# A change to a kernel

A Trainium2 kernel in raw Bass. Each change is traced through the code before it is run; then its result is given, and at the end why.

## The inputs

From the reference program:

~~~python
kernel_name = 'mk_adj_resnorm_d4_adj_r2_0f46ea'
~~~

The reference program's inputs, by name, type and shape:

~~~text
x: float32 [32, 256, 128]
adj: float32 [256, 256]
L0_gnn_bias_in: float32 [256, 128]
L0_gnn_bias_out: float32 [256, 128]
L0_gnn_gate_w_in: float32 [128, 1]
L0_gnn_gate_b_in: float32 [256, 1]
L0_gnn_gate_w_out: float32 [128, 1]
L0_gnn_gate_b_out: float32 [256, 1]
L0_gnn_loop_gate: float32 [128, 1]
L1_gnn_W1: float32 [256, 128]
L1_gnn_b1: float32 [256]
L1_gnn_g1: float32 [256]
L1_gnn_be1: float32 [256]
L1_gnn_W2: float32 [128, 256]
L1_gnn_b2: float32 [128]
L1_gnn_g2: float32 [128]
L1_gnn_be2: float32 [128]
L2_gnn_W: float32 [128, 128]
L2_gnn_a: float32 [256, 1]
L3_gnn_Wg0: float32 [128, 128]
L3_gnn_bg0: float32 [128]
L3_gnn_Wg1: float32 [128, 128]
L3_gnn_bg1: float32 [128]
L3_gnn_Wih: float32 [4, 512, 128]
L3_gnn_Whh: float32 [4, 512, 128]
L3_gnn_bih: float32 [4, 512]
L3_gnn_bhh: float32 [4, 512]
~~~

## The kernel

This version passes the check below. Parts that the changes do not touch are left out, as marked.

~~~python
from collections import namedtuple
from contextlib import ExitStack
import concourse.bass as bass
import numpy as np
from concourse import mybir
from concourse.alu_op_type import AluOpType as ALU
F32 = mybir.dt.float32
ACT = mybir.ActivationFunctionType
AX = mybir.AxisListType
P = 128
BATCH, NODES, FEAT = 32, 256, 128
NC = NODES // P
GB = 4
GROUPS = BATCH // GB
TILES = NC * GB
COLS = GB * NODES
HID = 256
HC = HID // P
BANK = 512
SKIPS = 4
NX = 4
EPS = 1e-5
SLOPE = 0.2
MASKED = -1e30
STEPS = [(1, 0, 0, NODES // 2), (1, 0, NODES // 2, NODES // 2)]
for _p in range(2, SKIPS + 1):
    STEPS += [(_p, _s, 0, NODES // _p) for _s in range(_p)]
NSTEP = len(STEPS)
I, F, G, O = range(4)
# ... lines 30 to 35 left out
NGATE = len(GATE_AT)
FORGETS = [sum(STEPS[j][1] > 0 for j in range(k)) for k in range(NSTEP + 1)]
LAST_BEFORE = {p: max(k for k in range(NSTEP) if STEPS[k][0] < p) for p in range(2, SKIPS + 1)}
EARLY = {}
_at = 0
for _name, _n in (("GW", 4), ("GBI", NC * GB * 4), ("BIO", 2 * NC * P)):
# ... lines 42 to 44 left out
LATER = {}
_at = 0
for _name, _n in (("bih", 16), ("bhh", 16), ("b1", 2), ("g1", 2), ("be1", 2), ("b2", 1), ("g2", 1), ("be2", 1),
                  ("AR", P + 1), ("WTR", P), ("W1T", HID), ("W2T", HC * P), ("WX", P + 1), ("WG", 2 * P), ("BG1", P), ("bg0", 1)):
# ... lines 49 to 51 left out
Front = namedtuple("Front", "PA PB AB X2 X2T MS E1 E2 WH Z Z2 kk1 kk2 MX ZM MM EB S4 RD")
def build(nc, x, xt, adj, early_in, later_in, lstm_w, out):
    ctx = ExitStack()
    with ctx:
        def sb(name, shape):
            return ctx.enter_context(nc.sbuf_tensor(name, [P] + shape, F32))
        def sem(name):
            return ctx.enter_context(nc.semaphore(name))
        def reach(eng, s, n):
            if isinstance(n, int) and n <= 0:
                return
            eng.wait_ge(s, n)
        X1 = sb("X1", [GROUPS, TILES * P])
        HB = sb("HB", [HC, GROUPS * COLS])
        O2T = HB[:, 0, :]
        late = HB[:, 1, :].rearrange("p (k n) -> p k n", k=4)
        MS, E1, E2 = (late[:, k, :].rearrange("p (t n) -> p t n", n=NODES) for k in range(3))
        HS = late[:, 3, 0:2 * BANK].rearrange("p (k n) -> p k n", k=2)
        ZF = late[:, 3, 2 * BANK:4 * BANK]
        AN = late[:, 0, 0:BANK].rearrange("p (c n) -> p c n", c=NC)
        DGS = late[:, 2, 0:P]
        four = sb("four", [NX, TILES * P])
        XIN = four
        Z2 = four[:, 0]
        OUT = four[:, 2:4]
        one_a = sb("one_a", [COLS])
        one_b = sb("one_b", [COLS])
        AG = S0T = one_b
        one_c = sb("one_c", [COLS])
        U = one_c
        one_d = sb("one_d", [COLS])
        H0T = one_d
        V = [one_d, one_a]
        Z = sb("Z", [TILES * P])
# ... lines 86 to 91 stand in the diff
        raw_f = raw[:]
        XT = raw[:].rearrange("p (k r) n -> p k (r n)", k=NX)
        TG = [raw_f[:, q, :] for q in range(4)]
        TC, CA, CF, CELL = (raw_f[:, 4 + q, :] for q in range(4))
        WT = sb("WT", [2, SKIPS * 4, P])
        ident = sb("ident", [P])
        AD = sb("AD", [2, NC, NODES])
        ADJ, ADJT = AD[:, 0], AD[:, 1]
        AHT = sb("AHT", [NC, NODES])
        SUMS = sb("SUMS", [NODES])
        ones = sb("ones", [P])
        NEG = sb("NEG", [NC, NODES])
        early = sb("early", [NEARLY])
        later = sb("later", [NLATER])
        def first(name):
            at, n = EARLY[name]
            return early[:, at:at + n]
        def rest(name):
            at, n = LATER[name]
            return later[:, at:at + n]
        GW = first("GW")
        GBI = first("GBI")
        BIO = first("BIO").rearrange("p (k c d) -> p k c d", k=2, c=NC)
        AR, WTR, W1T, WX = rest("AR"), rest("WTR"), rest("W1T"), rest("WX")
        W2T = rest("W2T").rearrange("p (c d) -> p c d", c=HC)
        WG = rest("WG").rearrange("p (k d) -> p k d", k=2)
        BG1 = rest("BG1")
        WA2 = sb("WA2", [P])
        BL = sb("BL", [SKIPS, 4])
        deg = sb("deg", [4, NC])
        dinv = sb("dinv", [NC])
        pw = sb("pw", [8])
        GZ = sb("GZ", [TILES, 4])
        GT = sb("GT", [TILES, 4])
        GG = [sb(f"GG{k}", [TILES, 4]) for k in range(2)]
        GS = [sb(f"GS{k}", [TILES]) for k in range(2)]
        ST1 = sb("ST1", [HC, GROUPS * 2, 6])
        ST2 = sb("ST2", [GROUPS * 2, 6])
        BN = sb("BN", [8, HC])
        BNM = sb("BNM", [HC, 2])
# ... lines 132 to 140 left out
        PA = ctx.enter_context(nc.psum_tensor("PA", [P, 2 * BANK], F32))
        PB = ctx.enter_context(nc.psum_tensor("PB", [P, 2 * BANK], F32))
        QQ = ctx.enter_context(nc.psum_tensor("QQ", [P, 4 * BANK], F32))
        Q = [QQ[:, k * BANK:(k + 1) * BANK] for k in range(4)]
        def banks(a, b):
            return [b[:, 0:BANK], b[:, BANK:], a[:, 0:BANK], a[:, BANK:]]
        def tiles(buf, n):
            return buf.rearrange("p (t n) -> p t n", n=n)
        QA, QB = QQ[:, 0:2 * BANK], QQ[:, 2 * BANK:]
        spare = raw[:].rearrange("p k n -> p (k n)")
        flat = four[:].rearrange("p k n -> p (k n)")
        fronts = [
            Front(PA, PB, banks(PA, PB), X2, one_a, MS, E1, E2, WH, Z, Z2, 0, 1, MX[0], ZM[0], MM[0], EB[0], S4[0], RD[0]),
            Front(QA, QB, banks(QA, QB), spare[:, 0:COLS], one_c, tiles(spare[:, COLS:3 * COLS], NODES),
                  tiles(late[:, 3, :], NODES), tiles(HT[:].rearrange("p k n -> p (k n)"), NODES),
                  tiles(flat[:, 2 * COLS:2 * COLS + TILES * (P + 2)], P + 2), four[:, 1], four[:, 1], 2, 2,
# ... lines 157 to 159 left out
        def before(g):
            return 0 if g == 1 else g
        (adj_in, early_ok, later_ok, lstm_in, sent0, sent1,
         ident0, ident_ok, exponent_ok, zero_ok, masks_ok) = (sem(n) for n in (
             "adj_in", "early_ok", "later_ok", "lstm_in", "sent0", "sent1", "ident0", "ident_ok", "exponent_ok", "zero_ok", "masks_ok"))
        x_in = [sem(f"x_in{k}") for k in range(NX)]
        xt_in = [sem(f"xt_in{k}") for k in range(NX)]
        sent = [sent0, sent1]
        setup_pe, setup_dve, setup_step, deg_ok, dinv_ok = (
# ... lines 169 to 176 stand in the diff
        bn_step, bn_var, bn_rstd, bn_ok = (sem(n) for n in ("bn_step", "bn_var", "bn_rstd", "bn_ok"))
        act_ok, out2_ps, out2_ok, out2_st = (sem(n) for n in ("act_ok", "out2_ps", "out2_ok", "out2_st"))
        (yt_ok, y_ps, z1_ok, x2t_ps, x2t_ok, s2_ps, wh_ps, wh_ok, max_ok, s4_ok, eb_a, eb_b, eb_ok, lin_ok, exps_ok,
         e_ok, et_ps, pt_ok, att_ps, rd_ok, z2_ok, sp_ps, sp_ok, y0_ps, y0_ok, h0_ok, y1_ps,
         y1_ok, h1_ps, h1_ok, ht_ps, zf_ok) = (sem(n) for n in (
             "yt_ok", "y_ps", "z1_ok", "x2t_ps", "x2t_ok", "s2_ps", "wh_ps", "wh_ok", "max_ok", "s4_ok", "eb_a",
             "eb_b", "eb_ok", "lin_ok", "exps_ok", "e_ok", "et_ps", "pt_ok", "att_ps", "rd_ok", "z2_ok", "sp_ps",
             "sp_ok", "y0_ps", "y0_ok", "h0_ok", "y1_ps", "y1_ok", "h1_ps", "h1_ok", "ht_ps",
             "zf_ok"))
        g_ps, g_ok, ca_ok, cf_ok, cell_ok, tc_ok, h_ok = (
            sem(n) for n in ("g_ps", "g_ok", "ca_ok", "cf_ok", "cell_ok", "tc_ok", "h_ok"))
        def tile(buf, c, b):
            t = c * GB + b
            return buf[:, t * P:(t + 1) * P]
        def tile_of(buf, g, c, b):
            at = (c * GB + b) * P
            return buf[:, g, at:at + P]
        def turned(buf, c, b):
            at = b * NODES + c * P
            return buf[:, at:at + P]
        ORDER = [(c, b) for c in range(NC) for b in range(GB)]
        def col(name, k=0, n=1):
            at = LATER[name][0] + k
            return later[:, at:at + n]
        def steps_view(buf, k):
            nw = STEPS[k][3]
            return buf[:, 0:nw * GB].rearrange("p (w b) -> p w b", b=GB)
# ... lines 204 to 207 left out
        def by_batch(buf):
            return buf.rearrange("p (n b) -> p b n", b=GB)
# ... lines 210 to 212 left out
        def upto(n):
            return min(n, GROUPS)
        def slots(slot):
            for s in range(2, GROUPS + 3):
                slot(s, s % 2, s < GROUPS, 1 <= s < GROUPS + 1, 2 <= s < GROUPS + 2, s >= 3)
        block = ctx.enter_context(nc.Block())
        @block.sync
        def _(sp):
            def load_xt(g):
                sp.dma_start(XT[:, g % NX], xt[g]).then_inc(xt_in[g % NX], 16)
            def load_x(g):
                sp.dma_start(XIN[:, g % NX], x[g]).then_inc(x_in[g % NX], 16)
            sp.dma_start(early[:], early_in).then_inc(early_ok, 16)
            load_xt(0)
# ... lines 227 to 234 stand in the diff
            for g in range(NX, GROUPS):
                sp.wait_ge(gate_ps, g - NX + 1)
                load_xt(g)
                sp.wait_ge(mix3, g - NX + 1)
                load_x(g)
            sp.dma_start(WT[:], lstm_w).then_inc(lstm_in, 16)
            def store(g, par):
                sp.wait_ge(ln[3]["out"], TILES * (g + 1))
                sp.dma_start(out[g], OUT[:, par]).then_inc(sent[par], 16)
            with sp.Fori(0, GROUPS // 2) as i:
                for par in range(2):
                    store(i * 2 + par, par)
            for par in range(2):
                sp.wait_ge(sent[par], 16 * GROUPS // 2)
        @block.gpsimd
        def _(pool):
            pool.memset(ident[:], 0.0).then_inc(ident0, 1)
            pool.wait_ge(ident0, 1)
            pool.affine_select(out=ident[:], in_=ident[:], compare_op=ALU.not_equal, fill=1.0, base=0,
# ... lines 254 to 296 stand in the diff
                pool.tensor_tensor(BN[:, 1 + 3 * k, 0:n], BN[:, 3 * k, 0:n], pw[:, 0:n], ALU.pow).then_inc(bn_rstd, 1)
            pool.wait_ge(yt_ok, 1)
            def scaled(g):
                if g >= GROUPS:
                    return
                o2 = O2T[:, g * COLS:(g + 1) * COLS]
                pool.tensor_scalar(o2, o2, BN[:, 4, 0:1], BN[:, 5, 0:1], ALU.mult, ALU.add).then_inc(yt_ok, 1)
            def tail(g, par):
                rstd(3, 2, g)
                pool.wait_ge(ln[3]["rstd"], g + 1)
                reach(pool, sent[par], (g - par) * 8)
                for t in range(TILES):
                    pool.tensor_scalar(OUT[:, par, t * P:(t + 1) * P], ZF[:, t * P:(t + 1) * P], MEAN[2][:, t:t + 1],
                                       RSD[2][:, t:t + 1], ALU.add, ALU.mult).then_inc(ln[3]["out"], 1)
            def weights(g):
                f = front(g)
                for b in range(GB):
                    pool.wait_ge(lin_ok, GB * g + b + 1)
                    reach(pool, et_ps, GB * before(g))
                    pool.tensor_tensor(f.E1[:, b:TILES:GB], f.E2[:, b:TILES:GB], f.MS[:, 2 * b:2 * b + 2], ALU.add).then_inc(e_ok, 1)
            def slot(s, par, A, B, L, T):
                if A:
                    rstd(1, 0, s)
                if T:
                    tail(s - 3, 1 - par)
                if A:
                    weights(s)
                    scaled(s + 2)
                    rstd(2, 1, s)
            scaled(1)
            rstd(1, 0, 0)
            rstd(1, 2, 1)
            scaled(2)
            scaled(3)
            weights(0)
            weights(1)
            rstd(2, 1, 0)
            rstd(2, 2, 1)
# ... lines 335 to 353 stand in the diff
                    pe.wait_ge(early_ok, 16)
                reach(pe, gate_z, g)
                for c, b in ORDER:
                    at = (c * GB + b) * 4
                    mm = pe.matmul(Q[3][:, at:at + 4], turned(XT[:, g % NX], c, b), GW, start=True, stop=True)
                mm.then_inc(gate_ps, 1)
            def neighbours(g):
                pe.wait_ge(x_in[g % NX], 16 * (g // NX + 1))
                reach(pe, mix1, TILES * g)
                for n in range(NC):
                    for m in range(NC):
                        mm = pe.matmul(PB[:, n * BANK:(n + 1) * BANK], ADJT[:, m, n * P:(n + 1) * P],
# ... lines 366 to 376 stand in the diff
                mm.then_inc(agg1_ps, 1)
            def widen(g):
                pe.wait_ge(agg1_ok, g + 1)
                for r in range(4):
# ... lines 381 to 393 stand in the diff
                    neighbours(g)
                spread(g - 1)
                if g + 2 < GROUPS:
                    gates(g + 2)
# ... lines 398 to 405 stand in the diff
                                       start=(h == 0), stop=(h == HC - 1))
                    mm.then_inc(out2_ps, 1)
            for g in range(GROUPS):
                output1(g)
            def a_residual(g):
                pe.wait_ge(yt_ok, g + 1)
                reach(pe, z2_ok, TILES * before(g))
                for c, b in ORDER:
                    at = g * COLS + b * NODES + c * P
                    mm = pe.transpose(tile(front(g).PA, c, b), O2T[:, at:at + P], ident[:])
                mm.then_inc(y_ps, 1)
            def a_turn(g):
                pe.wait_ge(ln[1]["out"], TILES * (g + 1))
                reach(pe, sp_ok, before(g))
                for c, b in ORDER:
                    mm = pe.transpose(turned(front(g).PA, c, b), tile(front(g).X2, c, b), ident[:])
                mm.then_inc(x2t_ps, 1)
            def a_scores(g):
                pe.wait_ge(x2t_ok, g + 1)
                reach(pe, y0_ok, before(g))
                f = front(g)
                for q in range(2):
                    mm = pe.matmul(f.PB[:, q * BANK:(q + 1) * BANK], WA2[:], f.X2T[:, q * BANK:(q + 1) * BANK],
                                   start=True, stop=True)
                mm.then_inc(s2_ps, 1)
            def a_project(g, c):
                if c:
                    pe.wait_ge(wh_ok, NC * g + c)
                for b in range(GB):
                    mm = pe.matmul(front(g).PA[:, b * NODES:b * NODES + P + 1], turned(front(g).X2T, c, b), WX, start=True, stop=True)
                mm.then_inc(wh_ps, 1)
            def a_turn_e(g):
                f = front(g)
                for b in range(GB):
                    pe.wait_ge(exps_ok, GB * g + b + 1)
                    if b == 0:
                        pe.wait_ge(max_ok, TILES * (g + 1))
                        reach(pe, y1_ok, before(g))
                    if b == 2:
                        pe.wait_ge(wh_ok, NC * (g + 1))
                        reach(pe, h1_ok, before(g))
                    for c in range(NC):
                        for m in range(NC):
                            at = m * NODES + c * P
                            mm = pe.transpose(f.AB[b][:, at:at + P], f.E1[:, c * GB + b, m * P:(m + 1) * P], ident[:])
                    mm.then_inc(et_ps, 1)
            def a_attend(g, batches):
                f = front(g)
                for b in batches:
                    pe.wait_ge(pt_ok, GB * g + b + 1)
                    for c in range(NC):
                        for m in range(NC):
                            mm = pe.matmul(f.AB[b][:, c * NODES:c * NODES + P + 2],
# ... lines 459 to 461 left out
            def a_spread0(g):
                pe.wait_ge(ln[2]["out"], TILES * (g + 1))
                pe.wait_ge(z1_ok, upto(g + 2))
                for b in range(GB):
                    for m in range(NC):
                        mm = pe.matmul(PA[:, b * NODES:(b + 1) * NODES], tile_of(X1, g, m, b), ADJT[:, m, :],
# ... lines 468 to 513 left out
            def t_turn(g, par):
                pe.wait_ge(h_ok, NSTEP * (g + 1))
                pe.wait_ge(z2_ok, upto(g + 3) * TILES)
                reach(pe, y1_ok, upto(g + 2)) if g + 3 >= GROUPS else None
                for c, b in ORDER:
                    mm = pe.transpose(tile(PB, c, b), by_batch(HT[:, par])[:, b, c * P:(c + 1) * P], ident[:])
# ... lines 520 to 568 left out
            a_turn_e(1)
            a_spread0(0)
            a_weigh0(0)
            a_attend(1, range(GB))
            a_weigh1(0)
            a_spread1(0)
            pe.wait_ge(lstm_in, 16)
            slots(slot)
        @block.scalar
# ... lines 578 to 584 stand in the diff
                act.wait_ge(gate_z, g + 1)
                act.activation(GT[:], GZ[:], ACT.Tanh, scale=0.5).then_inc(gate_t, 1)
            def loops(g):
                act.wait_ge(gate_g, g + 1)
                reach(act, both_ok, g)
                act.wait_ge(x_in[g % NX], 16 * (g // NX + 1))
                for c, b in ORDER:
# ... lines 592 to 597 stand in the diff
                act.activation(AG[:], PA[:], ACT.Copy).then_inc(agg1_ok, 1)
                for r in range(4):
# ... lines 600 to 622 stand in the diff
                act.activation(front(g).X2T[:], front(g).PA[:], ACT.Copy).then_inc(x2t_ok, 1)
            def a_projected(g, c):
                act.wait_ge(wh_ps, NC * g + c + 1)
                reach(act, att_ps, GB * before(g))
                reach(act, eb_ok, before(g))
                act.activation(front(g).WH[:, c * GB:(c + 1) * GB, 0:P + 1],
                               front(g).PA[:].rearrange("p (b n) -> p b n", b=GB)[:, :, 0:P + 1], ACT.Copy).then_inc(wh_ok, 1)
            def a_lin(g, batches):
                act.wait_ge(s4_ok, g + 1)
                act.wait_ge(max_ok, TILES * (g + 1))
                reach(act, e_ok, GB * before(g))
                f = front(g)
                for b in batches:
                    for c in range(NC):
                        t = c * GB + b
                        e = act.activation(f.E2[:, t], f.MS[:, 2 * b + c], ACT.Relu, bias=f.S4[:, t:t + 1], scale=4.0)
                    e.then_inc(lin_ok, 1)
            def a_exps(g, batches):
                act.wait_ge(eb_ok, g + 1)
                f = front(g)
                for b in batches:
                    act.wait_ge(e_ok, GB * g + b + 1)
                    for c in range(NC):
                        t = c * GB + b
                        e = act.activation(f.E1[:, t], f.E1[:, t], ACT.Exp, bias=f.EB[:, t:t + 1], scale=SLOPE)
                    e.then_inc(exps_ok, 1)
            def a_spread(g):
                act.wait_ge(sp_ps, g + 1)
                reach(act, y0_ps, g)
                act.activation(S0T[:], PA[:], ACT.Copy).then_inc(sp_ok, 1)
# ... lines 653 to 655 left out
            def lstm(g, k):
# ... lines 657 to 659 left out
                for q in gates_of(k):
                    act.wait_ge(g_ps, NGATE * g + GATE_AT[k, q] + 1)
                    reach(act, h_ok, j)
                    act.activation(TG[q][:, 0:n], Q[q][:, 0:n], ACT.Tanh, scale=0.5 if q == G else 0.25,
                                   bias=BL[:, p - 1, q:q + 1]).then_inc(g_ok, 1)
                act.wait_ge(cell_ok, j + 1)
                act.activation(TC[:, 0:n], CELL[:, 0:n], ACT.Tanh, scale=0.5).then_inc(tc_ok, 1)
            def slot(s, par, A, B, L, T):
# ... lines 668 to 670 left out
                norm_apply(2, front(s - 1).kk2, front(s - 1).Z2, X1[:, s - 1], s - 1) if B else None
# ... lines 672 to 692 left out
            norm_apply(1, 0, Z, X2, 0)
            a_turned(0)
            norm_apply(1, 2, front(1).Z, front(1).X2, 1)
# ... lines 696 to 704 left out
            norm_apply(2, 1, Z2, X1[:, 0], 0)
# ... lines 706 to 709 left out
        def _(dve):
            count = [0]
            def done(ins):
                count[0] += 1
                ins.then_inc(setup_step, 1)
                dve.wait_ge(setup_step, count[0])
            def gate_sum(g):
                dve.wait_ge(gate_ps, g + 1)
                if g == 0:
                    dve.wait_ge(early_ok, 16)
                reach(dve, gate_t, g)
                dve.tensor_tensor(GZ[:].rearrange("p t q -> p (t q)"), Q[3][:, 0:TILES * 4],
                                  GBI, ALU.add).then_inc(gate_z, 1)
# ... lines 723 to 728 stand in the diff
                dve.tensor_tensor(GS[g % 2][:], GG[g % 2][:, :, 0], GG[g % 2][:, :, 1], ALU.add).then_inc(gate_s, 1)
            dve.memset(WH[:], 1.0).then_inc(zero_ok, 1)
# ... lines 731 to 736 stand in the diff
                s = slice(c * P, (c + 1) * P)
                done(dve.tensor_tensor_reduce(DGS, ADJ[:, c, s], ident[:], 1.0, 0.0, ALU.mult, ALU.add, deg[:, 2, c:c + 1]))
            done(dve.tensor_reduce(deg[:, 0, :], ADJ, AX.X, ALU.add))
            done(dve.tensor_reduce(deg[:, 1, :], ADJT, AX.X, ALU.add))
            dve.tensor_tensor(deg[:, 0, :], deg[:, 0, :], deg[:, 1, :], ALU.add).then_inc(deg_ok, 1)
# ... lines 742 to 754 stand in the diff
                if c == 0:
                    done(diag)
# ... lines 757 to 773 stand in the diff
                dve.wait_ge(ln[k]["stats"], TILES * (g + 1))
                dve.tensor_tensor(SUM[kk][:], STL[kk][:, :, 1:3], STL[kk][:, :, 4:6], ALU.add).then_inc(ln[k]["sum"], 1)
                dve.tensor_tensor(DIF[kk][:], STL[kk][:, :, 1], STL[kk][:, :, 4], ALU.subtract).then_inc(ln[k]["dif"], 1)
                dve.wait_ge(ln[k]["dif"], g + 1)
                dve.tensor_tensor(SQD[kk][:], DIF[kk][:], DIF[kk][:], ALU.mult).then_inc(ln[k]["sqd"], 1)
                dve.wait_ge(ln[k]["sum"], g + 1)
                dve.tensor_scalar(MEAN[kk][:], SUM[kk][:, :, 0], -0.5, None, ALU.mult).then_inc(ln[k]["mean"], 1)
                dve.wait_ge(ln[k]["sqd"], g + 1)
                dve.scalar_tensor_tensor(out=SQD[kk][:], in0=SQD[kk][:], scalar=P / 4.0, in1=SUM[kk][:, :, 1],
                                         op0=ALU.mult, op1=ALU.add).then_inc(ln[k]["m2"], 1)
                dve.wait_ge(ln[k]["m2"], g + 1)
                dve.tensor_scalar(VAR[kk][:], SQD[kk][:], 1.0 / P, EPS, ALU.mult, ALU.add).then_inc(ln[k]["var"], 1)
            def norm_apply(k, kk, z, to, g):
                dve.wait_ge(ln[k]["rstd"], g + 1)
                for t in range(TILES):
# ... lines 789 to 822 stand in the diff
                step[0] += 1
                ins.then_inc(bn_step, 1)
                dve.wait_ge(bn_step, step[0])
            def batch_norm(k, stats, n, bias, gamma, beta):
                var, rs, sh = BN[:, 3 * k, 0:n], BN[:, 3 * k + 1, 0:n], BN[:, 3 * k + 2, 0:n]
# ... lines 828 to 835 stand in the diff
                then(dve.tensor_tensor(sh, sh, rs, ALU.mult))
                dve.tensor_tensor(sh, sh, beta, ALU.add).then_inc(bn_ok, 1)
            dve.wait_ge(hid_st, 4 * GROUPS)
            batch_norm(0, [ST1[:, h].rearrange("p a s -> p (a s)") for h in range(HC)], HC,
                       col("b1", 0, 2), col("g1", 0, 2), col("be1", 0, 2))
            for g in range(GROUPS):
                for q in range(2):
# ... lines 843 to 849 stand in the diff
            o2 = O2T[:, 0:COLS]
            dve.tensor_scalar(o2, o2, BN[:, 4, 0:1], BN[:, 5, 0:1], ALU.mult, ALU.add).then_inc(yt_ok, 1)
            def a_sum1(g):
                dve.wait_ge(y_ps, g + 1)
                f = front(g)
                dve.tensor_tensor(f.Z[:], f.PA[:], X1[:, g, :], ALU.add).then_inc(z1_ok, 1)
                dve.wait_ge(z1_ok, g + 1)
                norm_stats(1, f.kk1, f.Z, g)
            def a_max(g):
                dve.wait_ge(s2_ps, g + 1)
                reach(dve, att_ps, GB * before(g))
                f = front(g)
                for b in range(GB):
                    for c in range(NC):
                        t = c * GB + b
                        dve.tensor_tensor_reduce(f.MS[:, 2 * b + c], f.PB[:, b * NODES:(b + 1) * NODES], NEG[:, c], 1.0, -3e38,
                                                 ALU.add, ALU.max, f.MX[:, t:t + 1]).then_inc(max_ok, 1)
            def a_bias(g):
# ... lines 868 to 871 left out
                reach(dve, lin_ok, GB * before(g))
                dve.tensor_scalar(f.S4[:], s1, 4.0, None, ALU.mult).then_inc(s4_ok, 1)
                dve.tensor_tensor(f.ZM[:], f.MX[:], s1, ALU.add).then_inc(eb_a, 1)
                dve.wait_ge(eb_a, g + 1)
                dve.scalar_tensor_tensor(out=f.MM[:], in0=f.ZM[:], scalar=SLOPE, in1=f.ZM[:], op0=ALU.mult, op1=ALU.max).then_inc(eb_b, 1)
                dve.wait_ge(eb_b, g + 1)
                reach(dve, exps_ok, GB * before(g))
                dve.scalar_tensor_tensor(out=f.EB[:], in0=s1, scalar=SLOPE, in1=f.MM[:], op0=ALU.mult,
# ... lines 880 to 885 left out
            def a_sum2(g):
                f = front(g)
                for b in range(GB):
# ... lines 889 to 891 left out
                    for c in range(NC):
                        dve.scalar_tensor_tensor(out=tile(f.Z2, c, b), in0=f.AB[b][:, c * NODES:c * NODES + P],
                                                 scalar=f.RD[:, 2 * b + c:2 * b + c + 1], in1=tile(f.X2, c, b),
                                                 op0=ALU.mult, op1=ALU.add).then_inc(z2_ok, 1)
            def a_norm2(g):
                dve.wait_ge(z2_ok, TILES * (g + 1))
                norm_stats(2, front(g).kk2, front(g).Z2, g)
            def a_biased0(g):
                dve.wait_ge(y0_ps, g + 1)
                reach(dve, y1_ps, g)
                dve.scalar_tensor_tensor(out=H0T[:].rearrange("p (b n) -> p b n", b=GB),
                                         in0=SUMS[:].unsqueeze(1).broadcast_to([P, GB, NODES]), scalar=rest("bg0"),
                                         in1=PB[:].rearrange("p (b n) -> p b n", b=GB),
                                         op0=ALU.mult, op1=ALU.add).then_inc(y0_ok, 1)
            def a_biased1(g):
                dve.wait_ge(y1_ps, g + 1)
                reach(dve, h1_ps, g)
                dve.tensor_tensor(Y[:].rearrange("p (t d) -> p t d", d=P), PB[:].rearrange("p (t d) -> p t d", d=P),
                                  BG1.unsqueeze(1).broadcast_to([P, TILES, P]), ALU.add).then_inc(y1_ok, 1)
            def a_hidden(g, par):
                dve.wait_ge(h1_ps, g + 1)
                reach(dve, ht_ps, g - 1)
                dve.tensor_scalar(by_batch(HT[:, par]), PA[:].rearrange("p (b n) -> p b n", b=GB), 0.0, 2.0,
                                  ALU.max, ALU.mult).then_inc(h1_ok, 1)
            def lstm(g, par, k):
# ... lines 917 to 919 left out
                gate = NGATE * g
                dve.wait_ge(g_ok, gate + GATE_AT[k, G] + 1)
                target = CELL if s == 0 else CA
                reach(dve, tc_ok, j) if s == 0 else None
                dve.scalar_tensor_tensor(out=target[:, 0:n], in0=TG[I][:, 0:n], scalar=1.0, in1=TG[G][:, 0:n],
                                         op0=ALU.add, op1=ALU.mult).then_inc(cell_ok if s == 0 else ca_ok, 1)
                if s > 0:
                    f = FORGETS[NSTEP] * g + FORGETS[k] + 1
                    dve.wait_ge(g_ok, gate + GATE_AT[k, F] + 1)
                    dve.wait_ge(cell_ok, j)
                    dve.scalar_tensor_tensor(out=CF[:, 0:n], in0=TG[F][:, 0:n], scalar=1.0, in1=CELL[:, 0:n],
                                             op0=ALU.add, op1=ALU.mult).then_inc(cf_ok, 1)
                    dve.wait_ge(ca_ok, f)
                    dve.wait_ge(cf_ok, f)
                    dve.scalar_tensor_tensor(out=CELL[:, 0:n], in0=CF[:, 0:n], scalar=0.5, in1=CA[:, 0:n],
                                             op0=ALU.mult, op1=ALU.add).then_inc(cell_ok, 1)
                dve.wait_ge(g_ok, gate + GATE_AT[k, O] + 1)
# ... lines 937 to 941 left out
                dve.scalar_tensor_tensor(out=to, in0=steps_view(TG[O], k), scalar=1.0, in1=steps_view(TC, k),
                                         op0=ALU.add, op1=ALU.mult).then_inc(h_ok, 1)
            def t_sum(g):
                dve.wait_ge(ht_ps, g + 1)
                reach(dve, ln[3]["out"], TILES * g)
                dve.scalar_tensor_tensor(out=ZF[:], in0=PB[:], scalar=0.5, in1=X1[:, g, :], op0=ALU.mult,
                                         op1=ALU.add).then_inc(zf_ok, 1)
# ... lines 949 to 1036 left out
~~~

## The check

Each version is built for the chip and then run in the instruction-level simulator with its race detector on. The run must end, and the outputs must be finite and agree with the reference within bounds. A version can fail by a data race, a semaphore race, a deadlock, NaN or inf, wrong values, a read of memory that it has not written, or a refusal by the build. The simulator fills memory that was never written with NaN and refuses most reads of bytes that still belong to an earlier tile.

## Change 1, to the kernel above

~~~diff
--- before.py
+++ after.py
@@ -86,6 +86,7 @@
         X2 = sb("X2", [TILES * P])
         Y = sb("Y", [TILES * P])
         V2 = Y
+        ZS = [Z, X2]
         WH = sb("WH", [TILES, P + 2])
         HT = sb("HT", [2, COLS])
         raw = sb("raw", [8, BANK])
@@ -169,8 +170,8 @@
             sem(n) for n in ("setup_pe", "setup_dve", "setup_step", "deg_ok", "dinv_ok"))
         gate_ps, gate_z, gate_t, gate_g, gate_s = (
             sem(n) for n in ("gate_ps", "gate_z", "gate_t", "gate_g", "gate_s"))
-        agg0_ps, loop_ok, bias_a, bias_b, bias_ok, both_ok, mix1, mix3 = (
-            sem(n) for n in ("agg0_ps", "loop_ok", "bias_a", "bias_b", "bias_ok", "both_ok", "mix1", "mix3"))
+        agg0_ps, loop_ok, bias_a, bias_b, bias_ok, both_ok, mix1, mix2, mix3, norm_ok = (
+            sem(n) for n in ("agg0_ps", "loop_ok", "bias_a", "bias_b", "bias_ok", "both_ok", "mix1", "mix2", "mix3", "norm_ok"))
         ln = [{s: sem(f"ln{k}_{s}") for s in ("stats", "sum", "dif", "sqd", "mean", "m2", "var", "rstd", "off", "out")} for k in range(4)]
         agg1_ps, agg1_ok, hid_ps, hid_ok, hid_st = (
             sem(n) for n in ("agg1_ps", "agg1_ok", "hid_ps", "hid_ok", "hid_st"))
@@ -227,8 +228,8 @@
             sp.dma_start(AD[:], adj).then_inc(adj_in, 16)
             load_x(0)
             load_xt(1)
+            load_x(1)
             sp.dma_start(later[:], later_in).then_inc(later_ok, 16)
-            load_x(1)
             for g in range(2, NX):
                 load_xt(g)
                 load_x(g)
@@ -254,43 +255,58 @@
                                pattern=[[-1, P]], channel_multiplier=1).then_inc(ident_ok, 1)
             pool.memset(pw[:], -0.5).then_inc(exponent_ok, 1)
             pool.wait_ge(exponent_ok, 1)
-            pool.wait_ge(deg_ok, 2)
-            pool.tensor_tensor(dinv[:], deg[:, 3, :], pw[:, 0:NC], ALU.pow).then_inc(dinv_ok, 1)
             def rstd(k, kk, g):
                 pool.wait_ge(ln[k]["var"], g + 1)
                 pool.tensor_tensor(RSD[kk][:], VAR[kk][:], pw[:], ALU.pow).then_inc(ln[k]["rstd"], 1)
                 if k in (0, 2) or (k == 1 and g < 2):
                     pool.wait_ge(ln[k]["mean"], g + 1)
                     pool.wait_ge(ln[k]["rstd"], g + 1)
-                    reach(pool, ln[k]["out"], TILES * g)
+                    reach(pool, ln[k]["out"], TILES * (g - 1 if k == 0 else g))
                     pool.tensor_tensor(OFF[kk][:], MEAN[kk][:], RSD[kk][:], ALU.mult).then_inc(ln[k]["off"], 1)
+            def wide(k):
+                return BIO[:, k].unsqueeze(2).broadcast_to([P, NC, GB, P])
+            def gate(g, k):
+                return GG[g % 2][:, :, k:k + 1].rearrange("p (c b) q -> p c b q", c=NC).broadcast_to([P, NC, GB, P])
+            def by_tile(buf):
+                return buf.rearrange("p (c b d) -> p c b d", c=NC, b=GB)
+            def two_terms(g):
+                pool.wait_ge(gate_g, g + 1)
+                reach(pool, mix2, g)
+                pool.tensor_tensor(by_tile(V2[:]), wide(1), gate(g, 1), ALU.mult).then_inc(bias_a, 1)
+                pool.wait_ge(x_in[g % NX], 16)
+                pool.tensor_tensor(by_tile(U[:]), by_tile(XIN[:, g % NX]), gate(g, 2), ALU.mult).then_inc(bias_b, 1)
+            def sum_two(g):
+                pool.wait_ge(bias_a, g + 1)
+                pool.wait_ge(bias_b, g + 1)
+                pool.tensor_tensor(V2[:], V2[:], U[:], ALU.add).then_inc(both_ok, 1)
             def biases(g):
-                def wide(k):
-                    return BIO[:, k].unsqueeze(2).broadcast_to([P, NC, GB, P])
-                def gate(k):
-                    return GG[g % 2][:, :, k:k + 1].rearrange("p (c b) q -> p c b q", c=NC).broadcast_to([P, NC, GB, P])
                 pool.wait_ge(gate_g, g + 1)
-                reach(pool, mix1, TILES * (g - 1))
-                v = V[g % 2][:].rearrange("p (c b d) -> p c b d", c=NC, b=GB)
-                v2 = V2[:].rearrange("p (c b d) -> p c b d", c=NC, b=GB)
-                pool.tensor_tensor(v, wide(0), gate(0), ALU.mult).then_inc(bias_a, 1)
-                pool.tensor_tensor(v2, wide(1), gate(1), ALU.mult).then_inc(bias_b, 1)
+                pool.wait_ge(mix1, TILES * (g - 1))
+                pool.tensor_tensor(by_tile(V[g % 2][:]), wide(0), gate(g, 0), ALU.mult).then_inc(bias_a, 1)
+                pool.wait_ge(mix2, 2)
+                pool.tensor_tensor(by_tile(V2[:]), wide(1), gate(g, 1), ALU.mult).then_inc(bias_b, 1)
                 pool.wait_ge(bias_a, g + 1)
                 pool.wait_ge(bias_b, g + 1)
                 pool.tensor_tensor(V[g % 2][:], V[g % 2][:], V2[:], ALU.add).then_inc(bias_ok, 1)
             def with_loop(g):
-                pool.wait_ge(bias_ok, g + 1)
+                pool.wait_ge(bias_ok, g - 1)
                 pool.wait_ge(loop_ok, TILES * (g + 1))
                 pool.tensor_tensor(V[g % 2][:], V[g % 2][:], U[:], ALU.add).then_inc(both_ok, 1)
             pool.wait_ge(early_ok, 16)
-            biases(0)
-            with_loop(0)
-            for g in range(GROUPS):
-                if g + 1 < GROUPS:
-                    biases(g + 1)
-                rstd(0, 0, g)
+            two_terms(0)
+            pool.wait_ge(deg_ok, 2)
+            pool.tensor_tensor(dinv[:], deg[:, 3, :], pw[:, 0:NC], ALU.pow).then_inc(dinv_ok, 1)
+            sum_two(0)
+            two_terms(1)
+            rstd(0, 0, 0)
+            sum_two(1)
+            biases(2)
+            for g in range(1, GROUPS):
+                rstd(0, g % 2, g)
                 if g + 1 < GROUPS:
                     with_loop(g + 1)
+                if g + 2 < GROUPS:
+                    biases(g + 2)
             for k in range(2):
                 pool.wait_ge(bn_var, k + 1)
                 n = HC if k == 0 else 1
@@ -335,19 +351,19 @@
             slots(slot)
         @block.tensor
         def _(pe):
-            def setup():
+            def turn_adj():
                 pe.wait_ge(ident_ok, 1)
                 pe.wait_ge(zero_ok, 2)
                 for m in range(NC):
                     pe.matmul(Q[1][:, 0:NODES], ones[:], ADJT[:, m, :], start=(m == 0), stop=(m == NC - 1))
-                pe.wait_ge(later_ok, 16)
-                pe.matmul(Q[2][:, 0:P + 1], WTR, AR, start=True, stop=True).then_inc(setup_pe, 1)
                 pe.wait_ge(setup_dve, 1)
                 for c in range(NC):
                     for m in range(NC):
                         mm = pe.transpose(PA[:, m * NODES + c * P:m * NODES + (c + 1) * P], AN[:, c, m * P:(m + 1) * P], ident[:])
                 mm.then_inc(setup_pe, 1)
-            pe.wait_ge(adj_in, 16)
+            def vectors():
+                pe.wait_ge(later_ok, 16)
+                pe.matmul(Q[2][:, 0:P + 1], WTR, AR, start=True, stop=True).then_inc(setup_pe, 1)
             def gates(g):
                 pe.wait_ge(xt_in[g % NX], 16 * (g // NX + 1))
                 if g == 0:
@@ -366,11 +382,11 @@
                                        XIN[:, g % NX, m * BANK:(m + 1) * BANK], start=(m == 0), stop=(m == NC - 1))
                 mm.then_inc(agg0_ps, 1)
             def spread(g):
-                pe.wait_ge(ln[0]["out"], TILES * (g + 1))
                 if g == 0:
                     pe.wait_ge(setup_dve, 2)
                 reach(pe, agg1_ok, g)
                 for b in range(GB):
+                    pe.wait_ge(ln[0]["out"], TILES * g + NC * (b + 1))
                     for m in range(NC):
                         mm = pe.matmul(PA[:, b * NODES:(b + 1) * NODES], tile_of(X1, g, m, b), AHT[:, m, :],
                                        start=(m == 0), stop=(m == NC - 1))
@@ -381,13 +397,15 @@
                     q, h = divmod(r, HC)
                     n = 4 * g + r
                     reach(pe, hid_ok, n - 2)
+                    reach(pe, hid_st, n - 2) if n - 3 >= 4 * (GROUPS - 1) else None
                     pe.matmul(Q[n % 3][:], W1T[:, h * P:(h + 1) * P], AG[:, q * BANK:(q + 1) * BANK],
                               start=True, stop=True).then_inc(hid_ps, 1)
             gates(0)
             pe.wait_ge(adj_in, 16)
             neighbours(0)
             gates(1)
-            setup()
+            turn_adj()
+            vectors()
             gates(2)
             for g in range(1, GROUPS + 1):
                 if g < GROUPS:
@@ -398,8 +416,8 @@
                 widen(g - 1)
             pe.wait_ge(hid_ok, 4 * GROUPS)
             def output1(g):
-                pe.wait_ge(act_ok, 2 * (g + 1))
                 for q in range(2):
+                    pe.wait_ge(act_ok, HC * (2 * g + q + 1))
                     reach(pe, out2_ok, 2 * (g - 2) + q + 1)
                     for h in range(HC):
                         mm = pe.matmul(Q[2 * (g % 2) + q][:], W2T[:, h, :], HB[:, h, g * COLS + q * BANK:g * COLS + (q + 1) * BANK],
@@ -578,7 +596,7 @@
         def _(act):
             def norm_apply(k, kk, z, to, g):
                 act.wait_ge(ln[k]["off"], g + 1)
-                for t in range(TILES):
+                for t in [c * GB + b for b in range(GB) for c in range(NC)]:
                     act.activation(to[:, t * P:(t + 1) * P], z[:, t * P:(t + 1) * P], ACT.Identity, bias=OFF[kk][:, t:t + 1],
                                    scale=RSD[kk][:, t:t + 1]).then_inc(ln[k]["out"], 1)
             def squash(g):
@@ -592,6 +610,15 @@
                     t = c * GB + b
                     act.activation(tile(U, c, b), tile(XIN[:, g % NX], c, b), ACT.Copy,
                                    scale=GG[g % 2][:, t, 2:3]).then_inc(loop_ok, 1)
+            def first_bias(g):
+                act.wait_ge(gate_g, g + 1)
+                for c, b in ORDER:
+                    t = c * GB + b
+                    act.activation(tile(V[g % 2], c, b), BIO[:, 0, c, :], ACT.Copy, scale=GG[g % 2][:, t, 0:1]).then_inc(loop_ok, 1)
+            def scaled_adj():
+                act.wait_ge(dinv_ok, 1)
+                for c in range(NC):
+                    act.activation(AN[:, c, :], ADJ[:, c, :], ACT.Copy, scale=dinv[:, c:c + 1]).then_inc(norm_ok, 1)
             def hidden(g):
                 act.wait_ge(agg1_ps, g + 1)
                 reach(act, hid_ps, 4 * g)
@@ -600,23 +627,31 @@
                     q, h = divmod(r, HC)
                     n = 4 * g + r
                     act.wait_ge(hid_ps, n + 1)
+                    act.wait_ge(hid_st, n + 1) if g == GROUPS - 1 else None
                     act.activation(HB[:, h, g * COLS + q * BANK:g * COLS + (q + 1) * BANK], Q[n % 3][:], ACT.Copy).then_inc(hid_ok, 1)
             squash(0)
-            loops(0)
+            first_bias(0)
+            scaled_adj()
             squash(1)
-            for g in range(GROUPS + 1):
+            first_bias(1)
+            squash(2)
+            norm_apply(0, 0, ZS[0], X1[:, 0], 0)
+            for g in range(1, GROUPS + 1):
                 if g + 1 < GROUPS:
                     loops(g + 1)
-                if g >= 1:
-                    hidden(g - 1)
-                norm_apply(0, 0, Z, X1[:, g], g) if g < GROUPS else None
+                hidden(g - 1)
                 if g + 2 < GROUPS:
                     squash(g + 2)
+                norm_apply(0, g % 2, ZS[g % 2], X1[:, g], g) if g < GROUPS else None
             act.wait_ge(bn_ok, 1)
-            with act.Fori(0, GROUPS) as g:
+            with act.Fori(0, GROUPS * 2) as i:
                 for h in range(HC):
-                    v = HB[:, h, bass.ds(g * COLS, COLS)]
+                    v = HB[:, h, bass.ds(i * BANK, BANK)]
                     act.activation(v, v, ACT.Relu, bias=BN[:, 2, h:h + 1], scale=BN[:, 1, h:h + 1]).then_inc(act_ok, 1)
+            for q in range(2):
+                act.wait_ge(out2_st, 2 * (GROUPS - 1) + q + 1)
+                at = (GROUPS - 1) * COLS + q * BANK
+                act.activation(O2T[:, at:at + BANK], Q[2 * ((GROUPS - 1) % 2) + q][:], ACT.Copy).then_inc(out2_ok, 1)
             def a_turned(g):
                 act.wait_ge(x2t_ps, g + 1)
                 reach(act, wh_ps, NC * before(g))
@@ -723,6 +758,7 @@
             def gate_out(g):
                 dve.wait_ge(gate_t, g + 1)
                 reach(dve, loop_ok, TILES * (g - 1))
+                reach(dve, bias_a, g - 1)
                 reach(dve, bias_b, g - 1)
                 dve.tensor_scalar(GG[g % 2][:], GT[:], 0.5, 0.5, ALU.mult, ALU.add).then_inc(gate_g, 1)
                 dve.wait_ge(gate_g, g + 1)
@@ -731,6 +767,7 @@
             dve.memset(ones[:], 1.0).then_inc(zero_ok, 1)
             dve.wait_ge(zero_ok, 2)
             gate_sum(0)
+            gate_out(0)
             dve.wait_ge(adj_in, 16)
             dve.wait_ge(ident_ok, 1)
             for c in range(NC):
@@ -742,13 +779,9 @@
             dve.wait_ge(deg_ok, 1)
             dve.scalar_tensor_tensor(out=deg[:, 3, :], in0=deg[:, 0, :], scalar=1.0, in1=deg[:, 2, :],
                                      op0=ALU.add, op1=ALU.subtract).then_inc(deg_ok, 1)
-            gate_out(0)
-            dve.tensor_scalar(NEG[:], ADJ, 0.0, MASKED, ALU.is_equal, ALU.mult).then_inc(masks_ok, 1)
-            gate_sum(1)
             dve.wait_ge(dinv_ok, 1)
             for c in range(NC):
-                done(dve.tensor_scalar(AN[:, c, :], ADJ[:, c, :], dinv[:, c:c + 1], None, ALU.mult))
-            for c in range(NC):
+                dve.wait_ge(norm_ok, c + 1)
                 s = slice(c * P, (c + 1) * P)
                 diag = dve.scalar_tensor_tensor(out=AN[:, c, s], in0=ident[:], scalar=dinv[:, c:c + 1], in1=AN[:, c, s],
                                                 op0=ALU.mult, op1=ALU.add)
@@ -757,17 +790,18 @@
                 else:
                     diag.then_inc(setup_dve, 1)
             def setup_late():
+                dve.wait_ge(setup_pe, 1)
+                done(dve.tensor_scalar(AHT[:, 0, :], PA[:, 0:NODES], dinv[:, 0:1], None, ALU.mult))
+                done(dve.tensor_scalar(AHT[:, 1, :], PA[:, NODES:2 * NODES], dinv[:, 1:2], None, ALU.mult))
                 dve.wait_ge(later_ok, 16)
                 done(dve.tensor_tensor(BL[:].rearrange("p k q -> p (k q)"), col("bih", 0, 16), col("bhh", 0, 16), ALU.add))
                 done(dve.tensor_scalar(BL[:, :, 0:2], BL[:, :, 0:2], 0.5, None, ALU.mult))
                 done(dve.tensor_scalar(BL[:, :, 3:4], BL[:, :, 3:4], 0.5, None, ALU.mult))
-                dve.wait_ge(setup_pe, 1)
+                dve.wait_ge(setup_pe, 2)
                 done(dve.tensor_copy(WX[:, P:P + 1], Q[2][:, 0:1]))
                 done(dve.tensor_copy(SUMS[:], Q[1][:, 0:NODES]))
-                done(dve.tensor_copy(WA2[:], Q[2][:, 1:P + 1]))
-                dve.wait_ge(setup_pe, 2)
-                done(dve.tensor_scalar(AHT[:, 0, :], PA[:, 0:NODES], dinv[:, 0:1], None, ALU.mult))
-                dve.tensor_scalar(AHT[:, 1, :], PA[:, NODES:2 * NODES], dinv[:, 1:2], None, ALU.mult).then_inc(setup_dve, 1)
+                dve.tensor_copy(WA2[:], Q[2][:, 1:P + 1]).then_inc(setup_dve, 1)
+                dve.tensor_scalar(NEG[:], ADJ, 0.0, MASKED, ALU.is_equal, ALU.mult).then_inc(masks_ok, 1)
             def norm_stats(k, kk, z, g):
                 for t in range(TILES):
                     dve.bn_stats(STL[kk][:, t, :], z[:, t * P:(t + 1) * P]).then_inc(ln[k]["stats"], 1)
@@ -789,34 +823,50 @@
                     dve.tensor_scalar(to[:, t * P:(t + 1) * P], z[:, t * P:(t + 1) * P], MEAN[kk][:, t:t + 1],
                                       RSD[kk][:, t:t + 1], ALU.add, ALU.mult).then_inc(ln[k]["out"], 1)
             def mix(g):
+                z = ZS[g % 2]
                 dve.wait_ge(gate_s, g + 1)
                 dve.wait_ge(agg0_ps, g + 1)
-                dve.wait_ge(both_ok, g + 1)
-                reach(dve, ln[0]["out"], TILES * g)
+                if g < 2:
+                    dve.wait_ge(loop_ok, TILES * (g + 1))
+                else:
+                    dve.wait_ge(both_ok, g + 1)
+                reach(dve, ln[0]["out"], TILES * (g - 1))
                 for t in range(TILES):
-                    dve.scalar_tensor_tensor(out=Z[:, t * P:(t + 1) * P], in0=PB[:, t * P:(t + 1) * P], scalar=GS[g % 2][:, t:t + 1],
+                    dve.scalar_tensor_tensor(out=z[:, t * P:(t + 1) * P], in0=PB[:, t * P:(t + 1) * P], scalar=GS[g % 2][:, t:t + 1],
                                              in1=V[g % 2][:, t * P:(t + 1) * P], op0=ALU.mult, op1=ALU.add).then_inc(mix1, 1)
                 dve.wait_ge(mix1, TILES * (g + 1))
-                dve.scalar_tensor_tensor(out=Z[:], in0=Z[:], scalar=0.0, in1=XIN[:, g % NX], op0=ALU.max,
+                if g == 0:
+                    gate_sum(1)
+                if g < 2:
+                    dve.wait_ge(both_ok, g + 1)
+                    dve.tensor_tensor(z[:], z[:], V2[:], ALU.add).then_inc(mix2, 1)
+                    dve.wait_ge(mix2, g + 1)
+                if g == 0:
+                    gate_out(1)
+                dve.scalar_tensor_tensor(out=z[:], in0=z[:], scalar=0.0, in1=XIN[:, g % NX], op0=ALU.max,
                                          op1=ALU.add).then_inc(mix3, 1)
                 dve.wait_ge(mix3, g + 1)
-                norm_stats(0, 0, Z, g)
+                norm_stats(0, g % 2, z, g)
             def hidden_stats(g):
                 for r in range(4):
                     q, h = divmod(r, HC)
-                    dve.wait_ge(hid_ok, 4 * g + r + 1)
-                    dve.bn_stats(ST1[:, h, g * 2 + q, :], HB[:, h, g * COLS + q * BANK:g * COLS + (q + 1) * BANK]).then_inc(hid_st, 1)
+                    n = 4 * g + r
+                    if g < GROUPS - 1:
+                        dve.wait_ge(hid_ok, n + 1)
+                        src = HB[:, h, g * COLS + q * BANK:g * COLS + (q + 1) * BANK]
+                    else:
+                        dve.wait_ge(hid_ps, n + 1)
+                        src = Q[n % 3][:]
+                    dve.bn_stats(ST1[:, h, g * 2 + q, :], src).then_inc(hid_st, 1)
             for g in range(GROUPS):
-                if g + 1 < GROUPS:
-                    gate_out(g + 1)
                 mix(g)
                 if g == 0:
                     setup_late()
-                if g >= 2:
-                    hidden_stats(g - 2)
                 if g + 2 < GROUPS:
                     gate_sum(g + 2)
-            hidden_stats(GROUPS - 2)
+                    gate_out(g + 2)
+                if g >= 1:
+                    hidden_stats(g - 1)
             hidden_stats(GROUPS - 1)
             step = [0]
             def then(ins):
@@ -828,8 +878,8 @@
                 mean = BN[:, 6, 0:n]
                 for h in range(n):
                     then(dve.bn_aggr(BNM[:, h, :], stats[h]))
+                dve.tensor_scalar(var, BNM[:, 0:n, 1], EPS, None, ALU.add).then_inc(bn_var, 1)
                 then(dve.tensor_tensor(mean, BNM[:, 0:n, 0], bias, ALU.add))
-                dve.tensor_scalar(var, BNM[:, 0:n, 1], EPS, None, ALU.add).then_inc(bn_var, 1)
                 then(dve.tensor_tensor(sh, bias, mean, ALU.subtract))
                 dve.wait_ge(bn_rstd, k + 1)
                 then(dve.tensor_tensor(rs, rs, gamma, ALU.mult))
@@ -843,7 +893,8 @@
                     src = Q[2 * (g % 2) + q]
                     dve.wait_ge(out2_ps, 2 * g + 1 + q)
                     dve.bn_stats(ST2[:, g * 2 + q, :], src[:]).then_inc(out2_st, 1)
-                    dve.tensor_copy(O2T[:, g * COLS + q * BANK:g * COLS + (q + 1) * BANK], src[:]).then_inc(out2_ok, 1)
+                    if g < GROUPS - 1:
+                        dve.tensor_copy(O2T[:, g * COLS + q * BANK:g * COLS + (q + 1) * BANK], src[:]).then_inc(out2_ok, 1)
             dve.wait_ge(out2_st, 2 * GROUPS)
             batch_norm(1, [ST2[:].rearrange("p a s -> p (a s)")], 1, col("b2"), col("g2"), col("be2"))
             dve.wait_ge(bn_ok, 2)
~~~

### Trace

1. Hunks, in the diff's order.
 - `ZS = [Z, X2]` gives the first stage two z buffers.
 - Semaphores `mix2` and `norm_ok` are new.
 - `load_x(1)` is issued before `later`.
 - Pool: `two_terms`/`sum_two` serve groups 0 and 1 (V2, U, bias_a, bias_b, both_ok); `biases`/`with_loop` start at 2; `rstd(0, g % 2, g)`.
 - PE: `setup` splits into `turn_adj` and `vectors`; `spread` waits per batch; `widen` gains a `hid_st` wait; `output1` waits per half.
 - ACT: `norm_apply` runs batch-major; `first_bias` and `scaled_adj` are added; the last `hidden` waits on `hid_st`; the Relu loop has 16 trips; ACT makes the last two O2T copies.
 - DVE: setup order changes, `mix` adds V2 itself for g<2, `hidden_stats(7)` reads PSUM, `bn_var` comes earlier, and the last O2T copies are dropped.

2. Startup deadlock?
 - DVE `gate_sum(0)`, `gate_out(0)` need gate_ps 1 and gate_t 1; `squash(0)` is first on ACT. gate_g=1 frees `first_bias(0)` (loop_ok 8) and `two_terms(0)`.
 - DVE brings deg_ok to 2, pool gives dinv_ok, ACT `scaled_adj` gives norm_ok 1 and 2, and the diagonals give setup_dve 1.
 - `mix(0)` needs gate_s 1, agg0_ps 1, loop_ok 8, then `gate_sum(1)`, then both_ok 1 from `sum_two(0)`; mix2 becomes 1 and `gate_out(1)` follows `squash(1)`. `two_terms(1)` needs gate_g 2 and mix2 1.
 - `setup_late` needs setup_pe 1 then 2, both reachable. No cycle at startup.

3. Trips g=1 and 2.
 - `gate_out(2)` gives gate_g 3. `biases(2)` waits mix1 8 and mix2 2; mix2 2 comes from `mix(1)`, whose both_ok 2 is `sum_two(1)`, earlier on pool.
 - `with_loop(2)` needs bias_ok 1 (first increment, in `biases(2)`) and loop_ok 24; `loops(2)` needs both_ok 2.
 - DVE `gate_out(3)` needs gate_t 4 from `squash(3)`, after `hidden(0)`; that needs `spread(0)` and `widen(0)`, which need `norm_apply(0)` and gate_z 3 only.
 - Middle trip g=4: `mix(4)` waits ln out 24, given by `norm_apply(2)` at ACT trip 2. No wait points forward.

4. Do the gate and bias buffers survive? `gate_out(2)` overwrites GG[0] after loop_ok 8, bias_a 1, bias_b 1, which are all three readers. V[0] is rewritten after mix1 8, V2 after mix2 2, U by ACT after both_ok 2. `load_x(4)` waits mix3 1, which follows both_ok 1, hence pool's read of XIN[0]. GT: `squash(g+1)` needs `gate_sum(g+1)`, placed after `gate_out(g)` waited on gate_g. All ordered.

5. Double-buffered norm. `mix(g)` writes ZS[g%2] after out ≥ 8(g-1), so group g-2 has been read. RSD[kk] is written before the `out` wait in `rstd`, but var g+1 already follows that `mix` wait. MEAN and OFF follow likewise. X2 has no other use in this phase.

6. Batch-major `spread`. b=0 waits 8g+2; `norm_apply` has then done t=0 and t=4, exactly `tile_of(X1, g, 0, 0)` and `(1, 0)`. b=3 waits 8g+8. The order matches. The consumers of k=1 and k=2 that are printed wait for all eight; some are left out.

7. Setup on PE and PSUM. AHT reads PA after setup_pe 1, Q[1] and Q[2] are read after setup_pe 2, and `spread(0)` waits setup_dve 2 on the last DVE copy. AN is written by ACT, patched by DVE after norm_ok c+1, and read by PE after setup_dve 1; `hidden(0)` reuses those bytes after hid_ps. ADJT in `neighbours(0)` still has `pe.wait_ge(adj_in, 16)`. Activation Copy with a [P,1] scale is the form `loops` uses.

8. Last group's PSUM. For n=28..31 DVE reads Q[n%3] after hid_ps n+1, ACT after hid_st n+1, so two engines never read one bank together. PE n=31 overwrites Q[1], last used by n=28: it waits hid_ok 29 and hid_st 29. Fine.

9. Who orders HB group 7 between the ACT copy and the ACT Relu?
 - Formerly `hidden_stats(7)` waited hid_ok 32, so hid_st, then bn_ok, carried the copies' completion back to ACT.
 - Now DVE waits `hid_ps, n + 1` for group 7; its last hid_ok wait is 28. Then `dve.wait_ge(hid_st, 4 * GROUPS)` is met for group 7 by PSUM reads alone, `bn_ok` follows, and ACT has only `act.wait_ge(bn_ok, 1)`.
 - Copy n=28 is covered: PE n=31 waits hid_ok 29 before raising hid_ps 32. Copies n=29, 30 and 31 have no such path. `pe.wait_ge(hid_ok, 4 * GROUPS)` stands on PE and sends nothing back before the loop.
 - Relu trip i=14, h=1 reads HB[1, 7168:7680], written by n=29; i=15 reads what n=30 and 31 wrote. No ACT wait in the loop closes this.

10. Does same-engine order close it? The Trainium skill's VectorE page reports stale same-engine read-after-write without a semaphore, with a ScalarE accumulator case too; one intervening op removed the staleness measured on DVE. Here 28 or more Relus intervene, so the data would most likely be right. The check uses a race detector, however. The code waits on its own semaphores even at long distance: `gate_s` before GS, and `dve.wait_ge(hid_st, ...)` before ST1. That suggests program order alone is not accepted. The finding stands as a read-after-write on HB without completion order.

11. Remaining places.
 - `output1` at g, q waits act_ok 2(2g+q+1), which matches Relu trip 2g+q. PE's largest out2_ok wait is 12, all from DVE.
 - ACT copies Q[2], Q[3] after out2_st 15 and 16. `a_scores(1)` rewrites QB only after x2t_ok 2, a later ACT instruction. `scaled(7)` on pool follows `weights(5)`, whose lin_ok comes from ACT after those copies.
 - `batch_norm`: the moved var write reads BNM already waited by `then`, and mean is still waited before use.

12. Weighing. No cycle, wrong count, illegal operand or unwritten read appears. The one broken chain is hid_ok to hid_st to bn_ok for the last three HB copies, present on every schedule because no wait is there. The forecast is a data race reported between the group 7 Copy and Relu activations. The doubt is whether the detector treats ACT's own order as sufficient at that distance.

Verdict before the run: it fails with a data race (chance of passing: 40 in 100).

### Result

The version failed with a data race.

~~~text
RaceCondition: Single-core race (core 0)
READ(HB) without proper synchronization with prior op WRITE(HB) which is Activation instruction #176, but this READ is only synchronized with Activation instructions through #175.
Prior Instruction I-3005 : ACT Activation wait:S[hid_st]>=30 out=[dt.float32@HB_set+15360:[[16384, 128], [1, 512]]] in=[dt.float32@QQ_set+1024:[[2048, 128], [1, 512]], 0, 1, 0] func=ActivationFunctionType.Copy  update:S[hid_ok]++1
Current Instruction I-3031 : ACT Activation out=[dt.float32@HB_set:R[Activation_tmp_3029][[16384, 128], [1, 512]]] in=[dt.float32@HB_set:R[Activation_tmp_3029][[16384, 128], [1, 512]], dt.float32@BN_set+5:[[16, 128], [1, 1]], dt.float32@BN_set+3:[[16, 128], [1, 1]], 0] func=ActivationFunctionType.Relu  update:S[act_ok]++1
~~~

## Trying a fix

Step 9 found this fault. I-3005, waiting `hid_st` >= 30, is copy n=29, ACT instruction #176, and the Relu I-3031 is synchronized only through #175, copy n=28. ACT needs a `hid_ok` wait of its own covering copies 29 to 31 before the loop.

~~~diff
--- before.py
+++ after.py
@@ -645,4 +645,5 @@
                 norm_apply(0, g % 2, ZS[g % 2], X1[:, g], g) if g < GROUPS else None
             act.wait_ge(bn_ok, 1)
+            act.wait_ge(hid_ok, 4 * GROUPS)
             with act.Fori(0, GROUPS * 2) as i:
                 for h in range(HC):
~~~

`hid_ok` reaches 32 only when all the copies have completed, so every Relu reads and overwrites settled bytes, and DVE can still read the last group from PSUM. All 32 increments come from earlier ACT instructions whose own waits do not depend on the Relu loop, so no deadlock arises. The remaining risk is a second fault behind this one, perhaps around the last two `O2T` copies or at left-out lines; the printed waits appear to order them. Chance of passing: 88 in 100.

The patched version passed the check.

The run confirms that waiting for all 32 Copies closes the race and that no further fault shows; the patched version was not run on a chip. The wait cures the fault and keeps DVE's read of the last group from PSUM. The first Relus now wait for Copies that only later trips read. The try's "needs a `hid_ok` wait of its own" is too strict: a DVE wait for `hid_ok` 32 ahead of `bn_ok` would also carry the Copies' completion to ACT. The forecast's remark on left-out lines stayed a guess, and no other printed place needed a change to pass the check.

## Why change 1 failed

By the message, ACT program order does not order a read after a write; the Trainium skill's VectorE page denies it on DVE too. Before the change, `dve.wait_ge(hid_ok, 4 * g + r + 1)` reached 32 ahead of `bn_ok`.

Harm on a chip is unlikely but not settled: about 31 ACT activations lie between the pair, and the page's figure of one intervening op is for DVE.

The trace in hindsight. Step 9 decided it, and it named the exact pair.

Step 3 is false in "need `norm_apply(0)` and gate_z 3 only". That chain also needs setup_dve 2 in `spread(0)`, mix1 8 in `neighbours(1)`, and both_ok 2 in `loops(2)`, which ACT runs before `hidden(0)`. All are reachable.

Step 4 is false in "which are all three readers". The DVE add into GS also reads GG[0]; `mix` closes that with its `gate_s` wait.

The result settles the doubt of step 12: distance on ACT's own queue does not satisfy the detector. Step 10 had inferred this from the code's style. Step 6 left its omitted consumers open. The patched version passed, so no second fault lay behind this one in the check.

To carry over. When a change drops or replaces a wait, as when a read moves from a copy to its source, check whether the old wait also carried the writer's completion to a later access of the same bytes, including one on the writing engine itself.
